# A change to a kernel

A Trainium2 kernel in raw Bass. Each change is traced through the code before it is run; then its result is given, and at the end why.

## The inputs

The reference program's inputs, by name, type and shape:

~~~text
L0_attn_x: float32 [2, 2048, 128]
L0_attn_W_in: float32 [512, 128]
L0_attn_conv_w: float32 [256, 1, 4]
L0_attn_conv_b: float32 [256]
L0_attn_W_x: float32 [96, 256]
L0_attn_W_dt: float32 [256, 64]
L0_attn_b_dt: float32 [256]
L0_attn_A_log: float32 [256, 16]
L0_attn_W_out: float32 [128, 256]
L0_ffn_Wg: float32 [8, 128, 512]
L0_ffn_Wu: float32 [8, 128, 512]
L0_ffn_Wd: float32 [8, 512, 128]
L0_c: float32 [2, 128]
L0_wmod: float32 [128, 768]
~~~

## The kernel

This version passes the check below.

~~~python
from contextlib import ExitStack
import concourse.bass as bass
from concourse import mybir
F32 = mybir.dt.float32
F32R = mybir.dt.float32r
ALU = mybir.AluOpType
ACT = mybir.ActivationFunctionType
P = 128
B, S, H = 2, 2048, 128
D, N, R, K = 256, 16, 64, 4
NE, F = 8, 512
L = 512
NC = B * S // L
CB = S // L
HALVES = D // P
PAIRS = N // 2
UNITS = PAIRS * HALVES
TB = L // P
FB = F // P
NB = NE * FB
PARTS = 4
BLOCKS = NB // PARTS
SLOTS = 8
EPS = 1e-5
EXP_LN = "natural_log_exp_and_others"
MISC_PRE, MISC_POST = 6, 4
MISC = MISC_PRE + MISC_POST
def is_first(c):
    return isinstance(c, int) and c == 0
def build(nc, x, w_in, cols_in, w_x, w_dt, a_log, w_out, w_gu, w_d, c_t, w_mod, out, bc_dram):
    with ExitStack() as ctx:
        def sb(name, shape, dt=F32):
            return ctx.enter_context(nc.sbuf_tensor(name, shape, dt))
        def bank(name):
            return ctx.enter_context(nc.psum_tensor(name, [P, 512], F32))
        def sem(name):
            return ctx.enter_context(nc.semaphore(name))
        gu_hi = sb("gu_hi", [P, NE, 2, F], F32R)
        gu_lo = sb("gu_lo", [P, NE, 2, F], F32R)
        wd = sb("wd", [P, NB, H])
        w_in_sb = sb("w_in_sb", [P, 2 * D])
        w_x_sb = sb("w_x_sb", [P, HALVES, R + 2 * N])
        w_dt_sb = sb("w_dt_sb", [R, D])
        w_out_ga = sb("w_out_ga", [P, B, HALVES, H])
        cols = sb("cols", [P, HALVES, K + 2])
        a_neg = sb("a_neg", [P, HALVES, N])
        ident = sb("ident", [P, P])
        c_sb = sb("c_sb", [P, B])
        sc = sb("sc", [P, B])
        mod_sb = sb("mod_sb", [P, B, 6])
        gb_sign = sb("gb_sign", [P, B])
        minus_half = sb("minus_half", [P, TB])
        tok_z = sb("tok_z", [P, 2, L])
        tok, tok2 = (tok_z[:, k].rearrange("p (t h) -> p t h", t=TB) for k in range(2))
        ln_in = sb("ln_in", [P, 2, TB, 6])
        ln_mv = sb("ln_mv", [P, 2, TB, 2])
        ln_ve = sb("ln_ve", [P, 2, TB])
        ln_rstd = sb("ln_rstd", [P, 2, TB])
        h1 = sb("h1", [P, L])
        xs_ext = sb("xs_ext", [P, HALVES, K - 1 + L])
        halo = sb("halo", [P, CB + 1, HALVES, K - 1])
        xc = sb("xc", [P, HALVES, L])
        x_dbl = sb("x_dbl", [P, L])
        log_part = sb("log_part", [P, HALVES, L])
        delta = sb("delta", [P, HALVES, L])
        du = sb("du", [P, HALVES, L])
        ring = sb("ring", [P, SLOTS, 2, L])
        b_tile = sb("b_tile", [P, 2, 2, L])
        c_tile = sb("c_tile", [P, 4, 2, L])
        carry = sb("carry", [P, CB + 1, HALVES, N])
        y = sb("y", [P, HALVES, L])
        gate = sb("gate", [P, HALVES, L])
        x1 = sb("x1", [P, 2, TB, H])
        h2 = sb("h2", [P, L])
        h2_hi = sb("h2_hi", [P, L], F32R)
        h2_lo = sb("h2_lo", [P, L], F32R)
        p_tile = sb("p_tile", [P, BLOCKS, L])
        sc_wide, ga_row, ga_sign, w_out_sb = (p_tile[:, k, 0:2 * P].rearrange("p (b h) -> p b h", b=2) for k in range(4))
        f_t = xs_ext[:, 0, 0:L]
        g_bank = [bank("g0"), bank("g1")]
        u_bank = [bank("u0"), bank("u1")]
        acc = bank("acc")
        dbu_bank = [bank("dbu0"), bank("dbu1")]
        misc = bank("misc")
        small_in, gu_in, wd_in = sem("small_in"), sem("gu_in"), sem("wd_in")
        dve_set, act_set, pe_set, pool_set = sem("dve_set"), sem("act_set"), sem("pe_set"), sem("pool_set")
        hi_done, lo_done = sem("hi_done"), sem("lo_done")
        x_loaded, xres_loaded, out_stored, bc_stored = sem("x_loaded"), sem("xres_loaded"), sem("out_stored"), sem("bc_stored")
        b_loaded = [sem(f"b_loaded{i}") for i in range(2)]
        c_loaded = [sem(f"c_loaded{i}") for i in range(4)]
        bc_seen = sem("bc_seen")
        misc_filled, misc_drained = sem("misc_filled"), sem("misc_drained")
        ln_step = [sem("ln1_step"), sem("ln2_step")]
        ln_ready = [sem("ln1_ready"), sem("ln2_ready")]
        xn_ready = [sem("xn1_ready"), sem("xn2_ready")]
        h1_ready, xs_ready, halo_in, conv_step, conv_done, xc_ready = (
            sem("h1_ready"), sem("xs_ready"), sem("halo_in"), sem("conv_step"), sem("conv_done"), sem("xc_ready"))
        xdbl_ready, z_ready, sp_step, sp_ready, delta_ready, du_ready = (
            sem("xdbl_ready"), sem("z_ready"), sem("sp_step"), sem("sp_ready"), sem("delta_ready"), sem("du_ready"))
        exp_done, dbu_done, scan_step, scan_done, pool_step, unit_reduced = (
            sem("exp_done"), sem("dbu_done"), sem("scan_step"), sem("scan_done"), sem("pool_step"), sem("unit_reduced"))
        gate_ready, r_ready, x1_ready, h2_full, h2_step, h2_ready = (
            sem("gate_ready"), sem("r_ready"), sem("x1_ready"), sem("h2_full"), sem("h2_step"), sem("h2_ready"))
        g_ready, u_ready, silu_done, p_ready, acc_ready, ft_ready, ft_turned, out_ready = (
            sem("g_ready"), sem("u_ready"), sem("silu_done"), sem("p_ready"), sem("acc_ready"), sem("ft_ready"),
            sem("ft_turned"), sem("out_ready"))
        def chunk_rows(t, c):
            return t[bass.ts(c, P), :]
        def misc_pre(i, k):
            return k if isinstance(i, int) and i < 0 else MISC_PRE + MISC * i + 2 + k
        def misc_post(i, k):
            last = 0 if isinstance(i, int) and i == NC - 1 else MISC_PRE
            return MISC_PRE + MISC * i + k + (last if k >= 2 else 0)
        block = ctx.enter_context(nc.Block())
        @block.sync
        def _(sp):
            def load_x(c):
                if not is_first(c):
                    sp.wait_ge(delta_ready, HALVES * c)
                sp.dma_start(tok_z[:, 0], chunk_rows(x, c)).then_inc(x_loaded, 16)
            def load_residual(c, stored):
                if stored is not None:
                    sp.wait_ge(out_stored, stored)
                sp.dma_start(x1[:, c % 2].rearrange("p t h -> p (t h)"), chunk_rows(x, c)).then_inc(xres_loaded, 16)
            def store_bc(c):
                sp.wait_ge(xdbl_ready, c + 1)
                sp.dma_start(bc_dram[bass.ts(c, 2 * N), :], x_dbl[R:R + 2 * N, :]).then_inc(bc_stored, 16)
            def load_pair(c, j):
                if j == 0:
                    sp.wait_ge(bc_stored, 16 * (c + 1))
                    sp.sem_inc(bc_seen, 1)
                def rows(first):
                    return bc_dram[bass.ds(2 * N * c + first + 2 * j, 2), :].partition_broadcast(P)
                if not (is_first(c) and j < 2):
                    sp.wait_ge(dbu_done, 2 * N * c + 4 * (j - 1))
                sp.dma_start(b_tile[:, j % 2], rows(0)).then_inc(b_loaded[j % 2], 16)
                if not (is_first(c) and j < 4):
                    sp.wait_ge(unit_reduced, UNITS * c + 2 * (j - 3))
                sp.dma_start(c_tile[:, j % 4], rows(N)).then_inc(c_loaded[j % 4], 16)
            def store_out(c):
                sp.wait_ge(out_ready, c + 1)
                sp.dma_start(chunk_rows(out, c), x1[:, c % 2].rearrange("p t h -> p (t h)")).then_inc(out_stored, 16)
            load_x(0)
            for dst, src in ((c_sb, c_t), (w_in_sb, w_in), (cols, cols_in), (w_x_sb, w_x), (w_dt_sb, w_dt),
                             (a_neg, a_log)):
                sp.dma_start(dst[:], src).then_inc(small_in, 16)
            sp.dma_start(w_out_sb, w_out).then_inc(small_in, 16)
            sp.dma_start(b_tile[:].rearrange("p a b l -> p (a b l)")[:, 0:6 * H], w_mod).then_inc(small_in, 16)
            for e in range(NE):
                sp.dma_start(ring[:, e], w_gu[:, e]).then_inc(gu_in, 16)
                sp.wait_ge(gu_in, 16 * (e + 1))
            load_residual(0, None)
            sp.dma_start(wd[:], w_d).then_inc(wd_in, 16)
            store_bc(0)
            sp.wait_ge(pe_set, 2)
            load_pair(0, 0)
            load_pair(0, 1)
            def body(i, pre=True, late=True):
                if pre:
                    load_x(i + 1)
                load_pair(i, 2)
                load_pair(i, 3)
                if late:
                    store_out(i - 2)
                    load_residual(i, 16 * (i - 1))
                load_pair(i, 4)
                load_pair(i, 5)
                if pre:
                    store_bc(i + 1)
                load_pair(i, 6)
                load_pair(i, 7)
                if pre:
                    load_pair(i + 1, 0)
                    load_pair(i + 1, 1)
            body(0, late=False)
            load_residual(1, None)
            body(1, late=False)
            with sp.Fori(2, NC - 1) as i:
                body(i)
            body(NC - 1, pre=False)
            store_out(NC - 2)
            store_out(NC - 1)
            sp.wait_ge(out_stored, 16 * NC)
            sp.wait_ge(bc_stored, 16 * NC)
        @block.tensor
        def _(pe):
            def use_misc(k):
                if not is_first(k):
                    pe.wait_ge(misc_drained, k)
            def turn(dst, src, s_done):
                for t in range(TB):
                    last = nc.tensor.transpose(dst(t), src(t), ident[:])
                last.then_inc(s_done, 1)
            def pre_turn(c, k):
                use_misc(k)
                pe.wait_ge(xn_ready[0], c + 1)
                turn(lambda t: misc[:, t * P:(t + 1) * P], lambda t: tok[:, t, :], misc_filled)
            def in_proj(c, k, block_):
                use_misc(k)
                pe.wait_ge(h1_ready, c + 1)
                nc.tensor.matmul(misc[:], w_in_sb[:, block_ * P:(block_ + 1) * P], h1[:], start=True,
                                 stop=True).then_inc(misc_filled, 1)
            def x_proj(c, k):
                use_misc(k)
                pe.wait_ge(xc_ready, 2 * c + 2)
                for hf in range(HALVES):
                    last = nc.tensor.matmul(misc[0:R + 2 * N, :], w_x_sb[:, hf, :], xc[:, hf, :],
                                            start=(hf == 0), stop=(hf == 1))
                last.then_inc(misc_filled, 1)
            def dt_proj(c, k, hf):
                use_misc(k)
                pe.wait_ge(xdbl_ready, c + 1)
                nc.tensor.matmul(misc[:], w_dt_sb[:, hf * P:(hf + 1) * P], x_dbl[0:R, :], start=True,
                                 stop=True).then_inc(misc_filled, 1)
            def out_proj(c, k):
                use_misc(k)
                pe.wait_ge(r_ready, 2 * c + 2)
                for t in range(TB):
                    for hf in range(HALVES):
                        r_t = gate[:, hf, :].rearrange("p (q t) -> p t q", t=TB)[:, t, :]
                        last = nc.tensor.matmul(misc[:, t * P:(t + 1) * P], r_t, w_out_ga[:, c // CB, hf, :],
                                                start=(hf == 0), stop=(hf == 1))
                last.then_inc(misc_filled, 1)
            def post_turn(c, k):
                use_misc(k)
                pe.wait_ge(xn_ready[1], c + 1)
                turn(lambda t: misc[:, t * P:(t + 1) * P], lambda t: tok2[:, t, :], misc_filled)
            def gate_up(c, b):
                e, f = b // FB, (b % FB) * P
                if b == 0:
                    pe.wait_ge(h2_ready, c + 1)
                for which, to, used, s_done in ((0, g_bank, silu_done, g_ready), (1, u_bank, p_ready, u_ready)):
                    if b % BLOCKS >= 2:
                        pe.wait_ge(used, NB * c + b - 1)
                    w_hi, w_lo = gu_hi[:, e, which, f:f + P], gu_lo[:, e, which, f:f + P]
                    nc.tensor.matmul(to[b % 2][:], w_hi, h2_hi[:], start=True, stop=False)
                    nc.tensor.matmul(to[b % 2][:], w_hi, h2_lo[:], start=False, stop=False)
                    nc.tensor.matmul(to[b % 2][:], w_lo, h2_hi[:], start=False, stop=True).then_inc(s_done, 1)
            def down(c, b):
                pe.wait_ge(p_ready, NB * c + b + 1)
                last = nc.tensor.matmul(acc[:], wd[:, b, :], p_tile[:, b % BLOCKS, :], start=(b == 0),
                                        stop=(b == NB - 1))
                if b == NB - 1:
                    last.then_inc(acc_ready, 1)
            def ffn_tail(c):
                pe.wait_ge(ft_ready, c + 1)
                turn(lambda t: acc[:, t * P:(t + 1) * P],
                     lambda t: f_t.rearrange("p (q t) -> p t q", t=TB)[:, t, :], ft_turned)
            pe.wait_ge(small_in, 16 * 8)
            pe.wait_ge(act_set, 1)
            w_mod_sb = b_tile[:].rearrange("p a b l -> p (a b l)")[:, 0:6 * H]
            for k in range(6):
                last = nc.tensor.matmul(acc[:, B * k:B * k + B], w_mod_sb[:, k * H:(k + 1) * H], sc[:], start=True,
                                        stop=True)
            last.then_inc(pe_set, 1)
            pe.wait_ge(dve_set, 4)
            for b in range(B):
                last = nc.tensor.matmul(u_bank[0][:, b * H:(b + 1) * H], sc_wide[:, b, :],
                                        w_mod_sb[:, 2 * H:3 * H], start=True, stop=True)
            last.then_inc(pe_set, 1)
            pe.wait_ge(pool_set, 2)
            pre_turn(0, 0)
            in_proj(0, 1, 0)
            in_proj(0, 2, 1)
            x_proj(0, 3)
            dt_proj(0, 4, 0)
            dt_proj(0, 5, 1)
            def body(i, pre=True, ffn=True, tail=True):
                tasks = {}
                if tail:
                    tasks[0, 1] = lambda: ffn_tail(i - 2)
                tasks[0, -1] = lambda: in_proj(i, misc_post(i, 0), 2)
                tasks[0, 2] = lambda: in_proj(i, misc_post(i, 1), 3)
                if pre:
                    tasks[0, 4] = lambda: pre_turn(i + 1, misc_pre(i, 0))
                    tasks[0, 6] = lambda: in_proj(i + 1, misc_pre(i, 1), 0)
                    tasks[0, 7] = lambda: in_proj(i + 1, misc_pre(i, 2), 1)
                    tasks[1, 4] = lambda: x_proj(i + 1, misc_pre(i, 3))
                    tasks[1, 6] = lambda: dt_proj(i + 1, misc_pre(i, 4), 0)
                    tasks[1, 8] = lambda: dt_proj(i + 1, misc_pre(i, 5), 1)
                tasks[3, 7] = lambda: out_proj(i, misc_post(i, 2))
                tasks[3, 14] = lambda: post_turn(i, misc_post(i, 3))
                for part in range(PARTS):
                    for k in range(-1, 2 * BLOCKS):
                        if ffn and k >= 0:
                            (gate_up if k < BLOCKS else down)(i - 1, part * BLOCKS + k % BLOCKS)
                        if (part, k) in tasks:
                            tasks[part, k]()
            body(0, ffn=False, tail=False)
            pe.wait_ge(lo_done, NE)
            pe.wait_ge(wd_in, 16)
            body(1, tail=False)
            with pe.Fori(2, NC - 1) as i:
                body(i)
            body(NC - 1, pre=False)
            for part in range(PARTS):
                for k in range(2 * BLOCKS):
                    (gate_up if k < BLOCKS else down)(NC - 1, part * BLOCKS + k % BLOCKS)
                    if (part, k) == (0, 1):
                        ffn_tail(NC - 2)
            ffn_tail(NC - 1)
        @block.scalar
        def _(act):
            def turned(c, k, which, dst, s_done):
                act.wait_ge(misc_filled, k + 1)
                b = c // CB
                nc.scalar.activation(dst[:].rearrange("p (q t) -> p t q", t=TB),
                                     misc[:].rearrange("p (t q) -> p t q", t=TB), ACT.Identity,
                                     scale=mod_sb[:, b, which + 1:which + 2],
                                     bias=mod_sb[:, b, which:which + 1]).then_inc(s_done, 1)
                act.wait_ge(s_done, c + 1)
                act.sem_inc(misc_drained, 1)
            def pre_h(c, k):
                turned(c, k, 0, h1, h1_ready)
            def post_h(c, k):
                if not is_first(c):
                    act.wait_ge(h2_ready, c)
                turned(c, k, 3, h2, h2_full)
            def take_xs(c, k, hf):
                act.wait_ge(misc_filled, k + 1)
                if not is_first(c):
                    act.wait_ge(conv_done, HALVES * c)
                nc.scalar.activation(xs_ext[:, hf, K - 1:], misc[:], ACT.Copy).then_inc(xs_ready, 1)
                act.wait_ge(xs_ready, HALVES * c + hf + 1)
                act.sem_inc(misc_drained, 1)
            def silu_xc(c, hf):
                act.wait_ge(conv_done, HALVES * c + hf + 1)
                nc.scalar.activation(xc[:, hf, :], xc[:, hf, :], ACT.Silu).then_inc(xc_ready, 1)
            def take_xdbl(c, k):
                act.wait_ge(misc_filled, k + 1)
                if not is_first(c):
                    act.wait_ge(bc_stored, 16 * c)
                nc.scalar.activation(x_dbl[0:R + 2 * N, :], misc[0:R + 2 * N, :], ACT.Copy).then_inc(xdbl_ready, 1)
                act.wait_ge(xdbl_ready, c + 1)
                act.sem_inc(misc_drained, 1)
            def take_z(c, k, hf):
                act.wait_ge(misc_filled, k + 1)
                bias = cols[:, hf, K + 1:K + 2]
                nc.scalar.activation(tok_z[:, hf, :], misc[:], ACT.Identity, bias=bias)
                if not is_first(c):
                    act.wait_ge(delta_ready, HALVES * c)
                nc.scalar.activation(log_part[:, hf, :], misc[:], ACT.Abs, bias=bias).then_inc(z_ready, 1)
                act.wait_ge(z_ready, HALVES * c + hf + 1)
                act.sem_inc(misc_drained, 1)
            def softplus(c):
                act.wait_ge(z_ready, HALVES * (c + 1))
                for hf in range(HALVES):
                    nc.scalar.activation(log_part[:, hf, :], log_part[:, hf, :], ACT.Exp, scale=-1.0).then_inc(sp_step, 1)
                for hf in range(HALVES):
                    act.wait_ge(sp_step, HALVES * c + hf + 1)
                    nc.scalar.activation(log_part[:, hf, :], log_part[:, hf, :], ACT.Ln, bias=1.0).then_inc(sp_ready, 1)
            def exps(c, first, last_):
                for u in range(first, last_ + 1):
                    j, hf = u // HALVES, u % HALVES
                    act.wait_ge(delta_ready, HALVES * c + HALVES)
                    if is_first(c) and u < SLOTS:
                        act.wait_ge(lo_done, u + 1)
                    else:
                        act.wait_ge(unit_reduced, UNITS * c + u - SLOTS + 1)
                    for m in range(2):
                        n = 2 * j + m
                        last = nc.scalar.activation(ring[:, u % SLOTS, m, :], delta[:, hf, :], ACT.Exp,
                                                    scale=a_neg[:, hf, n:n + 1])
                    last.then_inc(exp_done, 1)
            def silu_gate(c, k, hf):
                act.wait_ge(misc_filled, k + 1)
                nc.scalar.activation(gate[:, hf, :], misc[:], ACT.Silu).then_inc(gate_ready, 1)
                act.wait_ge(gate_ready, HALVES * c + hf + 1)
                act.sem_inc(misc_drained, 1)
            def silu_g(c, b):
                act.wait_ge(g_ready, NB * c + b + 1)
                nc.scalar.activation(p_tile[:, b % BLOCKS, :], g_bank[b % 2][:], ACT.Silu).then_inc(silu_done, 1)
            def ffn_out(c):
                act.wait_ge(acc_ready, c + 1)
                nc.scalar.activation(f_t, acc[:], ACT.Identity, scale=mod_sb[:, c // CB, 5:6]).then_inc(ft_ready, 1)
            act.wait_ge(small_in, 16 * 8)
            nc.scalar.activation(sc[:], c_sb[:], ACT.Silu).then_inc(act_set, 1)
            nc.scalar.activation(a_neg[:], a_neg[:], ACT.Exp).then_inc(act_set, 1)
            act.wait_ge(act_set, 2)
            nc.scalar.activation(a_neg[:], a_neg[:], ACT.Copy, scale=-1.0).then_inc(act_set, 1)
            for e in range(NE):
                act.wait_ge(gu_in, 16 * (e + 1))
                nc.scalar.activation(gu_hi[:, e], ring[:, e], ACT.Copy).then_inc(hi_done, 1)
            act.wait_ge(dve_set, 10)
            act.wait_ge(act_set, 3)
            pre_h(0, 0)
            take_xs(0, 1, 0)
            take_xs(0, 2, 1)
            silu_xc(0, 0)
            silu_xc(0, 1)
            take_xdbl(0, 3)
            take_z(0, 4, 0)
            take_z(0, 5, 1)
            nc.scalar.preload_act_table_set(EXP_LN)
            softplus(0)
            exps(0, 0, 7)
            def body(i, pre=True, ffn=True):
                for part in range(PARTS):
                    if part in (1, 2) or (part == 3 and pre):
                        nc.scalar.preload_act_table_set(EXP_LN)
                    if part == 1:
                        exps(i, 8, 12)
                    if part == 2:
                        exps(i, 13, 15)
                        if pre:
                            softplus(i + 1)
                    if part == 3 and pre:
                        exps(i + 1, 0, 3)
                    nc.scalar.preload_act_table(ACT.Silu)
                    behind = {}
                    if part == 0:
                        behind[-1] = lambda: silu_gate(i, misc_post(i, 0), 0)
                        behind[2] = lambda: silu_gate(i, misc_post(i, 1), 1)
                        if pre:
                            behind[4] = lambda: pre_h(i + 1, misc_pre(i, 0))
                            behind[6] = lambda: take_xs(i + 1, misc_pre(i, 1), 0)
                            behind[7] = lambda: take_xs(i + 1, misc_pre(i, 2), 1)
                    if part == 1 and pre:
                        behind[0] = lambda: silu_xc(i + 1, 0)
                        behind[1] = lambda: silu_xc(i + 1, 1)
                        behind[4] = lambda: take_xdbl(i + 1, misc_pre(i, 3))
                        behind[6] = lambda: take_z(i + 1, misc_pre(i, 4), 0)
                        behind[7] = lambda: take_z(i + 1, misc_pre(i, 5), 1)
                    for k in range(-1, BLOCKS):
                        if ffn and k >= 0:
                            silu_g(i - 1, part * BLOCKS + k)
                        if k in behind:
                            behind[k]()
                if pre:
                    nc.scalar.preload_act_table_set(EXP_LN)
                    exps(i + 1, 4, 7)
                post_h(i, misc_post(i, 3))
                if ffn:
                    ffn_out(i - 1)
            body(0, ffn=False)
            with act.Fori(1, NC - 1) as i:
                body(i)
            body(NC - 1, pre=False)
            for b in range(NB):
                silu_g(NC - 1, b)
            ffn_out(NC - 1)
        @block.vector
        def _(dve):
            def norm_stats(which, c, src):
                step, base = ln_step[which], 4 * c
                stats, mv = ln_in[:, which], ln_mv[:, which]
                for t in range(TB):
                    last = nc.vector.bn_stats(stats[:, t, :], src(t))
                last.then_inc(step, 1)
                dve.wait_ge(step, base + 1)
                dve.sem_inc(step, 1)
                for t in range(TB):
                    last = nc.vector.bn_aggr(mv[:, t, :], stats[:, t, :])
                last.then_inc(step, 1)
                dve.wait_ge(step, base + 3)
                nc.vector.tensor_scalar(ln_ve[:, which, :], mv[:, :, 1], EPS, None, ALU.add).then_inc(step, 1)
            def norm_apply(which, c, src, dst):
                dve.wait_ge(ln_ready[which], c + 1)
                for t in range(TB):
                    last = nc.vector.tensor_scalar(dst(t), src(t), ln_mv[:, which, t, 0:1],
                                                   ln_rstd[:, which, t:t + 1], ALU.subtract, ALU.mult)
                last.then_inc(xn_ready[which], 1)
            def pre_stats(c):
                dve.wait_ge(x_loaded, 16 * (c + 1))
                norm_stats(0, c, lambda t: tok[:, t, :])
            def pre_apply(c):
                norm_apply(0, c, lambda t: tok[:, t, :], lambda t: tok[:, t, :])
            def conv(c, hf):
                n_step, n_halo = (K - 1) * (HALVES * c + hf), 2 * (HALVES * c + hf)
                nc.vector.tensor_copy(xs_ext[:, hf, 0:K - 1], halo[:, c % CB, hf, :]).then_inc(halo_in, 1)
                dve.wait_ge(halo_in, n_halo + 1)
                dve.wait_ge(xs_ready, HALVES * c + hf + 1)
                nc.vector.tensor_copy(halo[:, c % CB + 1, hf, :], xs_ext[:, hf, L:]).then_inc(halo_in, 1)
                nc.vector.tensor_scalar(xc[:, hf, :], xs_ext[:, hf, K - 1:], cols[:, hf, K - 1:K], cols[:, hf, K:K + 1],
                                        ALU.mult, ALU.add).then_inc(conv_step, 1)
                for k in range(K - 1):
                    dve.wait_ge(conv_step, n_step + k + 1)
                    nc.vector.scalar_tensor_tensor(out=xc[:, hf, :], in0=xs_ext[:, hf, k:k + L],
                                                   scalar=cols[:, hf, k:k + 1], in1=xc[:, hf, :], op0=ALU.mult,
                                                   op1=ALU.add).then_inc(conv_step if k < K - 2 else conv_done, 1)
                dve.wait_ge(halo_in, n_halo + 2)
                dve.wait_ge(conv_done, HALVES * c + hf + 1)
            def finish_delta(c, hf):
                if hf == 0 and not is_first(c):
                    dve.wait_ge(exp_done, UNITS * c)
                dve.wait_ge(sp_ready, HALVES * c + hf + 1)
                nc.vector.scalar_tensor_tensor(out=delta[:, hf, :], in0=tok_z[:, hf, :], scalar=0.0,
                                               in1=log_part[:, hf, :], op0=ALU.max,
                                               op1=ALU.add).then_inc(delta_ready, 1)
            def take_du(c, hf):
                dve.wait_ge(delta_ready, HALVES * c + hf + 1)
                nc.vector.tensor_tensor(du[:, hf, :], delta[:, hf, :], xc[:, hf, :], ALU.mult).then_inc(du_ready, 1)
            def dbu(c, j, hf, m):
                if m == 0:
                    dve.wait_ge(b_loaded[j % 2], 16 * (PAIRS // 2 * c + j // 2 + 1))
                    dve.wait_ge(du_ready, HALVES * c + HALVES)
                if not (is_first(c) and j == 0 and hf == 0):
                    dve.wait_ge(scan_step, 2 * N * c + 2 * (HALVES * j + hf) + m - 1)
                nc.vector.tensor_tensor(dbu_bank[m][:], du[:, hf, :], b_tile[:, j % 2, m, :],
                                        ALU.mult).then_inc(dbu_done, 1)
            def scan(c, j, hf, m):
                u = HALVES * j + hf
                if m == 0:
                    dve.wait_ge(exp_done, UNITS * c + u + 1)
                dve.wait_ge(dbu_done, 2 * N * c + 2 * u + m + 1)
                n = 2 * j + m
                h = ring[:, u % SLOTS, m, :]
                nc.vector.tensor_tensor_scan(h, h, dbu_bank[m][:], carry[:, c % CB, hf, n:n + 1], ALU.mult,
                                             ALU.add).then_inc(scan_step, 1)
            def keep_carry(c, j, hf):
                u = HALVES * j + hf
                dve.wait_ge(scan_step, 2 * N * c + 2 * u + 2)
                nc.vector.tensor_copy(carry[:, c % CB + 1, hf, 2 * j:2 * j + 2],
                                      ring[:, u % SLOTS, :, L - 1]).then_inc(scan_done, 1)
            def times_u(c, b):
                dve.wait_ge(silu_done, NB * c + b + 1)
                dve.wait_ge(u_ready, NB * c + b + 1)
                p = p_tile[:, b % BLOCKS, :]
                nc.vector.tensor_tensor(p, u_bank[b % 2][:], p, ALU.mult).then_inc(p_ready, 1)
            def gated(c):
                dve.wait_ge(gate_ready, HALVES * (c + 1))
                dve.wait_ge(unit_reduced, UNITS * (c + 1))
                for hf in range(HALVES):
                    nc.vector.tensor_tensor(gate[:, hf, :], gate[:, hf, :], y[:, hf, :], ALU.mult).then_inc(r_ready, 1)
            def residual(c, k):
                dve.wait_ge(misc_filled, k + 1)
                dve.wait_ge(xres_loaded, 16 * (c + 1))
                t = x1[:, c % 2].rearrange("p t h -> p (t h)")
                nc.vector.tensor_tensor(t, misc[:], t, ALU.add).then_inc(x1_ready, 1)
                dve.wait_ge(x1_ready, c + 1)
                dve.sem_inc(misc_drained, 1)
            def post_stats(c):
                norm_stats(1, c, lambda t: x1[:, c % 2, t, :])
            def post_apply(c):
                norm_apply(1, c, lambda t: x1[:, c % 2, t, :], lambda t: tok2[:, t, :])
            def split_h2(c):
                dve.wait_ge(h2_full, c + 1)
                nc.vector.tensor_copy(h2_hi[:], h2[:]).then_inc(h2_step, 1)
                dve.wait_ge(h2_step, c + 1)
                nc.vector.tensor_tensor(h2_lo[:], h2[:], h2_hi[:].bitcast(F32), ALU.subtract).then_inc(h2_ready, 1)
            def add_ffn(c):
                dve.wait_ge(ft_turned, c + 1)
                t = x1[:, c % 2].rearrange("p t h -> p (t h)")
                nc.vector.tensor_tensor(t, acc[:], t, ALU.add).then_inc(out_ready, 1)
            nc.vector.memset(halo[:], 0.0).then_inc(dve_set, 1)
            nc.vector.memset(carry[:], 0.0).then_inc(dve_set, 1)
            nc.vector.memset(sc_wide, 1.0).then_inc(dve_set, 1)
            dve.wait_ge(act_set, 1)
            dve.wait_ge(dve_set, 3)
            for b in range(B):
                last = nc.vector.tensor_scalar(sc_wide[:, b, :], sc_wide[:, b, :], sc[:, b:b + 1], None, ALU.mult)
            last.then_inc(dve_set, 1)
            pre_stats(0)
            pre_apply(0)
            dve.wait_ge(pe_set, 1)
            nc.vector.tensor_copy(mod_sb[:], acc[:, 0:6 * B].rearrange("p (k b) -> p b k", b=B)).then_inc(dve_set, 1)
            dve.wait_ge(dve_set, 5)
            for k in (1, 4):
                last = nc.vector.tensor_scalar(mod_sb[:, :, k], mod_sb[:, :, k], 1.0, None, ALU.add)
            last.then_inc(dve_set, 1)
            def clamp(v, sign, count):
                nc.vector.tensor_scalar(sign, v, 0.0, 2.0, ALU.is_ge, ALU.mult).then_inc(dve_set, 1)
                dve.wait_ge(dve_set, count + 1)
                nc.vector.tensor_scalar(sign, sign, -1.0, None, ALU.add).then_inc(dve_set, 1)
                dve.wait_ge(dve_set, count + 2)
                nc.vector.tensor_tensor(v, v, sign, ALU.mult).then_inc(dve_set, 1)
                dve.wait_ge(dve_set, count + 3)
                nc.vector.scalar_tensor_tensor(out=v, in0=v, scalar=0.25, in1=sign, op0=ALU.max,
                                               op1=ALU.mult).then_inc(dve_set, 1)
                dve.wait_ge(dve_set, count + 4)
            clamp(mod_sb[:, :, 5], gb_sign[:], 6)
            dve.wait_ge(pe_set, 2)
            nc.vector.tensor_copy(ga_row, u_bank[0][:, 0:B * H].rearrange("p (b h) -> p b h", b=B)).then_inc(dve_set, 1)
            dve.wait_ge(dve_set, 11)
            clamp(ga_row, ga_sign, 11)
            for b in range(B):
                for hf in range(HALVES):
                    last = nc.vector.tensor_tensor(w_out_ga[:, b, hf, :], w_out_sb[:, hf, :], ga_row[:, b, :], ALU.mult)
            last.then_inc(dve_set, 1)
            dve.wait_ge(dve_set, 16)
            conv(0, 0)
            conv(0, 1)
            for hf in range(HALVES):
                finish_delta(0, hf)
                take_du(0, hf)
            late = []
            def keep_late():
                if late:
                    keep_carry(*late.pop())
            def unit(c, u, *between):
                j, hf = u // HALVES, u % HALVES
                own = [lambda: dbu(c, j, hf, 0), lambda: dbu(c, j, hf, 1), lambda: scan(c, j, hf, 0),
                       lambda: scan(c, j, hf, 1)]
                for k, step in enumerate(own):
                    step()
                    if k == 0:
                        keep_late()
                    if k >= len(own) - len(between) and between[k - len(own) + len(between)]:
                        between[k - len(own) + len(between)]()
                late.append((c, j, hf))
            for u in range(4):
                unit(0, u)
            keep_late()
            def body(i, pre=True, ffn=True, tail=True):
                blocks = iter(range(NB))
                def mults(n):
                    return [lambda b=next(blocks): times_u(i - 1, b) for _ in range(n)] if ffn else []
                def now(steps):
                    for step in steps:
                        step()
                if pre:
                    pre_stats(i + 1)
                unit(i, 4, *mults(2))
                if tail:
                    add_ffn(i - 2)
                if pre:
                    pre_apply(i + 1)
                now(mults(2))
                unit(i, 5, *mults(3))
                now(mults(1))
                if pre:
                    conv(i + 1, 0)
                unit(i, 6)
                if pre:
                    conv(i + 1, 1)
                unit(i, 7, *mults(3))
                unit(i, 8, *mults(3))
                unit(i, 9, *mults(2))
                unit(i, 10)
                unit(i, 11)
                unit(i, 12)
                unit(i, 13, *mults(4))
                unit(i, 14, *mults(4))
                if pre:
                    finish_delta(i + 1, 0)
                    finish_delta(i + 1, 1)
                unit(i, 15)
                keep_late()
                if pre:
                    take_du(i + 1, 0)
                    take_du(i + 1, 1)
                    dve.wait_ge(scan_done, UNITS * (i + 1))
                    unit(i + 1, 0)
                    unit(i + 1, 1, *mults(4))
                else:
                    now(mults(4))
                if pre:
                    unit(i + 1, 2, *mults(2))
                else:
                    now(mults(2))
                gated(i)
                now(mults(2))
                residual(i, misc_post(i, 2))
                post_stats(i)
                if pre:
                    unit(i + 1, 3, lambda: post_apply(i), None, None)
                    keep_late()
                else:
                    post_apply(i)
                split_h2(i)
            body(0, ffn=False, tail=False)
            body(1, tail=False)
            with dve.Fori(2, NC - 1) as i:
                body(i)
            body(NC - 1, pre=False)
            add_ffn(NC - 2)
            for b in range(NB):
                times_u(NC - 1, b)
            add_ffn(NC - 1)
        @block.gpsimd
        def _(pool):
            def rstd(which, c):
                pool.wait_ge(ln_step[which], 4 * (c + 1))
                nc.gpsimd.tensor_tensor(ln_rstd[:, which, :], ln_ve[:, which, :], minus_half[:],
                                        ALU.pow).then_inc(ln_ready[which], 1)
            def reduce_unit(c, u):
                j, hf = u // HALVES, u % HALVES
                step = 2 * (UNITS * c + u)
                pool.wait_ge(scan_done, UNITS * c + u + 1)
                if hf == 0:
                    pool.wait_ge(c_loaded[j % 4], 16 * (PAIRS // 4 * c + j // 4 + 1))
                hc = ring[:, u % SLOTS]
                nc.gpsimd.tensor_tensor(hc, hc, c_tile[:, j % 4], ALU.mult).then_inc(pool_step, 1)
                pool.wait_ge(pool_step, step + 1)
                nc.gpsimd.tensor_tensor(hc[:, 0, :], hc[:, 0, :], hc[:, 1, :], ALU.add).then_inc(pool_step, 1)
                if j == 0:
                    return
                pool.wait_ge(pool_step, step + 2)
                if j == 1:
                    if hf == 0 and not is_first(c):
                        pool.wait_ge(r_ready, HALVES * c)
                    so_far = ring[:, (u - HALVES) % SLOTS, 0, :]
                else:
                    pool.wait_ge(unit_reduced, UNITS * c + u - 1)
                    so_far = y[:, hf, :]
                nc.gpsimd.tensor_tensor(y[:, hf, :], so_far, hc[:, 0, :], ALU.add).then_inc(unit_reduced, 1)
                if (j, hf) == (1, 1):
                    pool.wait_ge(unit_reduced, UNITS * c + 2)
                    pool.sem_inc(unit_reduced, 2)
            nc.gpsimd.memset(minus_half[:], -0.5).then_inc(pool_set, 1)
            nc.gpsimd.memset(ident[:], 0.0).then_inc(pool_set, 1)
            pool.wait_ge(pool_set, 2)
            nc.gpsimd.affine_select(out=ident[:], in_=ident[:], compare_op=ALU.not_equal, fill=1.0, base=0,
                                    pattern=[[-1, P]], channel_multiplier=1).then_inc(pool_set, 1)
            rstd(0, 0)
            for e in range(NE):
                pool.wait_ge(hi_done, e + 1)
                nc.gpsimd.tensor_tensor(gu_lo[:, e], ring[:, e], gu_hi[:, e].bitcast(F32),
                                        ALU.subtract).then_inc(lo_done, 1)
            for u in range(4):
                reduce_unit(0, u)
            def body(i, pre=True):
                if pre:
                    rstd(0, i + 1)
                for u in range(4, UNITS):
                    reduce_unit(i, u)
                if pre:
                    reduce_unit(i + 1, 0)
                    reduce_unit(i + 1, 1)
                rstd(1, i)
                if pre:
                    reduce_unit(i + 1, 2)
                    reduce_unit(i + 1, 3)
            with pool.Fori(0, NC - 1) as i:
                body(i)
            body(NC - 1, pre=False)
def kernel(**inputs):
    import numpy as np
    import concourse.bacc as bacc
    from concourse.bass_utils import run_bass_kernel_spmd
    a = {k: np.asarray(v) for k, v in inputs.items()}
    def halves(t):
        return t.reshape(HALVES, P, -1).transpose(1, 0, 2)
    cols = np.concatenate([halves(a["L0_attn_conv_w"].reshape(D, K)), halves(a["L0_attn_conv_b"].reshape(D, 1)),
                           halves(a["L0_attn_b_dt"].reshape(D, 1))], axis=2)
    gu = np.stack([a["L0_ffn_Wg"], a["L0_ffn_Wu"]], axis=2)
    arrays = {
        "x": a["L0_attn_x"].reshape(NC * P, TB * H),
        "w_in": a["L0_attn_W_in"].T,
        "cols": cols,
        "w_x": halves(a["L0_attn_W_x"].T),
        "w_dt": a["L0_attn_W_dt"].T,
        "a_log": halves(a["L0_attn_A_log"]),
        "w_out": halves(a["L0_attn_W_out"].T),
        "w_gu": gu.transpose(1, 0, 2, 3),
        "w_d": a["L0_ffn_Wd"].reshape(NB, P, H).transpose(1, 0, 2),
        "c_t": a["L0_c"].T,
        "w_mod": a["L0_wmod"],
    }
    arrays = {k: np.ascontiguousarray(v) for k, v in arrays.items()}
    nc = bacc.Bacc("TRN2", target_bir_lowering=False, num_devices=1)
    t = {k: nc.dram_tensor("in_" + k, v.shape, F32, kind="ExternalInput").ap() for k, v in arrays.items()}
    out = nc.dram_tensor("out_tokens", (NC * P, TB * H), F32, kind="ExternalOutput").ap()
    bc_dram = nc.dram_tensor("bc_rows", (NC * 2 * N, L), F32, kind="Internal").ap()
    build(nc, t["x"], t["w_in"], t["cols"], t["w_x"], t["w_dt"], t["a_log"], t["w_out"], t["w_gu"],
          t["w_d"], t["c_t"], t["w_mod"], out, bc_dram)
    r = run_bass_kernel_spmd(nc, [{"in_" + k: v for k, v in arrays.items()}], core_ids=[0])
    return r.results[0]["out_tokens"].reshape(B, S, H)
~~~

## The check

Each version is built for the chip and then run in the instruction-level simulator with its race detector on. The run must end, and the outputs must be finite and agree with the reference within bounds. A version can fail by a data race, a semaphore race, a deadlock, NaN or inf, wrong values, a read of memory that it has not written, or a refusal by the build. The simulator fills memory that was never written with NaN and refuses most reads of bytes that still belong to an earlier tile.

## Change 1, to the kernel above

~~~diff
--- before.py
+++ after.py
@@ -82,7 +82,8 @@
         acc = bank("acc")
         dbu_bank = [bank("dbu0"), bank("dbu1")]
         misc = bank("misc")
-        small_in, gu_in, wd_in = sem("small_in"), sem("gu_in"), sem("wd_in")
+        small_in, wd_in = sem("small_in"), sem("wd_in")
+        gu_in = [sem(f"gu_in{k}") for k in range(NE // 2)]
         dve_set, act_set, pe_set, pool_set = sem("dve_set"), sem("act_set"), sem("pe_set"), sem("pool_set")
         hi_done, lo_done = sem("hi_done"), sem("lo_done")
         x_loaded, xres_loaded, out_stored, bc_stored = sem("x_loaded"), sem("xres_loaded"), sem("out_stored"), sem("bc_stored")
@@ -90,6 +91,7 @@
         c_loaded = [sem(f"c_loaded{i}") for i in range(4)]
         bc_seen = sem("bc_seen")
         misc_filled, misc_drained = sem("misc_filled"), sem("misc_drained")
+        hc_ready = sem("hc_ready")
         ln_step = [sem("ln1_step"), sem("ln2_step")]
         ln_ready = [sem("ln1_ready"), sem("ln2_ready")]
         xn_ready = [sem("xn1_ready"), sem("xn2_ready")]
@@ -146,9 +148,8 @@
                 sp.dma_start(dst[:], src).then_inc(small_in, 16)
             sp.dma_start(w_out_sb, w_out).then_inc(small_in, 16)
             sp.dma_start(b_tile[:].rearrange("p a b l -> p (a b l)")[:, 0:6 * H], w_mod).then_inc(small_in, 16)
-            for e in range(NE):
-                sp.dma_start(ring[:, e], w_gu[:, e]).then_inc(gu_in, 16)
-                sp.wait_ge(gu_in, 16 * (e + 1))
+            for k in range(NE // 2):
+                sp.dma_start(ring[:, 2 * k:2 * k + 2], w_gu[:, 2 * k:2 * k + 2]).then_inc(gu_in[k], 16)
             load_residual(0, None)
             sp.dma_start(wd[:], w_d).then_inc(wd_in, 16)
             store_bc(0)
@@ -184,6 +185,12 @@
             sp.wait_ge(bc_stored, 16 * NC)
         @block.tensor
         def _(pe):
+            def add_unit(u):
+                pe.wait_ge(hc_ready, u + 1)
+                for m in range(2):
+                    last = nc.tensor.matmul(g_bank[u % HALVES][:], ident[:], ring[:, u % SLOTS, m, :],
+                                            start=(u < HALVES and m == 0), stop=(u >= UNITS - HALVES and m == 1))
+                last.then_inc(unit_reduced, 1)
             def use_misc(k):
                 if not is_first(k):
                     pe.wait_ge(misc_drained, k)
@@ -265,6 +272,8 @@
             x_proj(0, 3)
             dt_proj(0, 4, 0)
             dt_proj(0, 5, 1)
+            for u in range(4):
+                add_unit(u)
             def body(i, pre=True, ffn=True, tail=True):
                 tasks = {}
                 if tail:
@@ -286,6 +295,8 @@
                             (gate_up if k < BLOCKS else down)(i - 1, part * BLOCKS + k % BLOCKS)
                         if (part, k) in tasks:
                             tasks[part, k]()
+                        if is_first(i) and part < 3 and k > 0 and k % 4 == 3:
+                            add_unit(4 * part + 4 + k // 4)
             body(0, ffn=False, tail=False)
             pe.wait_ge(lo_done, NE)
             pe.wait_ge(wd_in, 16)
@@ -378,9 +389,6 @@
             nc.scalar.activation(a_neg[:], a_neg[:], ACT.Exp).then_inc(act_set, 1)
             act.wait_ge(act_set, 2)
             nc.scalar.activation(a_neg[:], a_neg[:], ACT.Copy, scale=-1.0).then_inc(act_set, 1)
-            for e in range(NE):
-                act.wait_ge(gu_in, 16 * (e + 1))
-                nc.scalar.activation(gu_hi[:, e], ring[:, e], ACT.Copy).then_inc(hi_done, 1)
             act.wait_ge(dve_set, 10)
             act.wait_ge(act_set, 3)
             pre_h(0, 0)
@@ -521,7 +529,8 @@
                 dve.wait_ge(gate_ready, HALVES * (c + 1))
                 dve.wait_ge(unit_reduced, UNITS * (c + 1))
                 for hf in range(HALVES):
-                    nc.vector.tensor_tensor(gate[:, hf, :], gate[:, hf, :], y[:, hf, :], ALU.mult).then_inc(r_ready, 1)
+                    y_hf = g_bank[hf][:] if is_first(c) else y[:, hf, :]
+                    nc.vector.tensor_tensor(gate[:, hf, :], gate[:, hf, :], y_hf, ALU.mult).then_inc(r_ready, 1)
             def residual(c, k):
                 dve.wait_ge(misc_filled, k + 1)
                 dve.wait_ge(xres_loaded, 16 * (c + 1))
@@ -578,8 +587,15 @@
                     last = nc.vector.tensor_tensor(w_out_ga[:, b, hf, :], w_out_sb[:, hf, :], ga_row[:, b, :], ALU.mult)
             last.then_inc(dve_set, 1)
             dve.wait_ge(dve_set, 16)
+            def take_hi(first, last_):
+                for e in range(first, last_ + 1):
+                    if e % 2 == 0:
+                        dve.wait_ge(gu_in[e // 2], 16)
+                    nc.vector.tensor_copy(gu_hi[:, e], ring[:, e]).then_inc(hi_done, 1)
+            take_hi(0, 3)
             conv(0, 0)
             conv(0, 1)
+            take_hi(4, 7)
             for hf in range(HALVES):
                 finish_delta(0, hf)
                 take_du(0, hf)
@@ -675,11 +691,14 @@
                                         ALU.pow).then_inc(ln_ready[which], 1)
             def reduce_unit(c, u):
                 j, hf = u // HALVES, u % HALVES
-                step = 2 * (UNITS * c + u)
+                step = 2 * (UNITS * (c - 1) + u)
                 pool.wait_ge(scan_done, UNITS * c + u + 1)
                 if hf == 0:
                     pool.wait_ge(c_loaded[j % 4], 16 * (PAIRS // 4 * c + j // 4 + 1))
                 hc = ring[:, u % SLOTS]
+                if is_first(c):
+                    nc.gpsimd.tensor_tensor(hc, hc, c_tile[:, j % 4], ALU.mult).then_inc(hc_ready, 1)
+                    return
                 nc.gpsimd.tensor_tensor(hc, hc, c_tile[:, j % 4], ALU.mult).then_inc(pool_step, 1)
                 pool.wait_ge(pool_step, step + 1)
                 nc.gpsimd.tensor_tensor(hc[:, 0, :], hc[:, 0, :], hc[:, 1, :], ALU.add).then_inc(pool_step, 1)
@@ -687,7 +706,7 @@
                     return
                 pool.wait_ge(pool_step, step + 2)
                 if j == 1:
-                    if hf == 0 and not is_first(c):
+                    if hf == 0:
                         pool.wait_ge(r_ready, HALVES * c)
                     so_far = ring[:, (u - HALVES) % SLOTS, 0, :]
                 else:
@@ -721,7 +740,8 @@
                 if pre:
                     reduce_unit(i + 1, 2)
                     reduce_unit(i + 1, 3)
-            with pool.Fori(0, NC - 1) as i:
+            body(0)
+            with pool.Fori(1, NC - 1) as i:
                 body(i)
             body(NC - 1, pre=False)
 def kernel(**inputs):
~~~

### Trace

1. Hunks in order.
 - `gu_in` becomes four semaphores; `hc_ready` is new.
 - SP loads w_gu in four DMAs of two ring slots each and no longer waits between them.
 - PE gains `add_unit`: ident times ring into `g_bank[u % 2]`, with an increment of `unit_reduced`. Four calls stand before `body(0)` and twelve inside it.
 - ACT loses the `gu_hi` copies and their `gu_in` waits.
 - DVE's `gated(0)` reads `g_bank`; DVE gains `take_hi`.
 - Pool: chunk 0 does only the multiply, with `hc_ready`; `step` is rebased by one chunk; the `r_ready` test loses `not is_first(c)`; `body(0)` is peeled out of the loop.

2. Weight loads. DMA k fills slots 2k and 2k+1 from experts 2k and 2k+1: `[P,2,2,512]` on both sides, 8 KiB per partition. Each semaphore has one DMA, so 16 means landed; the Trainium skill's DMA page warns that in-flight DMAs sharing one semaphore let early engine completions fill a count, and that cannot occur here. Did the removed SP waits protect a later DMA? `load_residual(0, None)` and wd write buffers not used before, and `load_pair(0, 0)` still follows `sp.wait_ge(pe_set, 2)`. Nothing depended on them.

3. `gu_hi` writer. The removed ACT block carried waits on `gu_in`. DVE now waits `gu_in[e // 2]` at even e, and odd e follows on the same queue. Pool reads `ring[:, e]` and `gu_hi[:, e]` after `hi_done` e+1. ACT overwrites slot u only after `lo_done` u+1, which covers Pool's read and, through `hi_done`, DVE's. PE reads `gu_hi` after `lo_done` 8. A DVE copy into F32R is the form already used for `h2_hi`.

4. Can the new place of `take_hi` stall start-up? `take_hi(0, 3)` needs only DMAs. `take_hi(4, 7)` follows `conv(0, 1)`, which needs `xs_ready` 2 from ACT, then PE, then `xn_ready`, then Pool's `rstd(0, 0)`. That rstd stands before Pool's `lo_done` loop. ACT reaches `exps(0, 0, 7)` only after `softplus(0)`, and Pool's loop then completes. There is no cycle.

5. `add_unit` operands. ident is F32 `[128,128]`, moving `ring[:, slot, m, :]` is `[128,512]` F32, and the output is one 2 KiB bank. ident was written before rstd on Pool, and PE has used it in `pre_turn(0, 0)` before any `add_unit`. Start is set for (u=0, m=0) in g0 and (u=1, m=0) in g1, stop for u=14 and 15 at m=1. Each bank holds one group, and misc groups in between are in another bank, so `first_mm` clearing, which covers one bank by the PSUM page, does not touch them. The result is the sum over all 16 states per half.

6. Which units run? `k > 0 and k % 4 == 3` gives k = 3, 7, 11, 15. Part 0: units 4 to 7; part 1: 8 to 11; part 2: 12 to 15. With 0 to 3 before the body, that is 16 increments, the same total as Pool's 1+1+2+12 per chunk. `is_first(i)` is false for a loop register.

7. Slot reuse. `exps(0, 8)` waits `unit_reduced` 1, which is unit 0's last matmul, so PE has read slot 0. `exps(1, 0)` waits 9, unit 8. PE's matmuls complete in program order, so the counts name units. c_tile: `load_pair(0, 4)` waits 2, units 0 and 1; `load_pair(1, 0)` waits 10, units 8 and 9. Pool's reads precede `hc_ready`, which precedes those matmuls.

8. Two engines now increment `unit_reduced`. Can Pool's chunk 1 increments mix with PE's? The first is `reduce_unit(1, 2)`, behind `pool.wait_ge(r_ready, HALVES * c)` = 2. r_ready comes from `gated(0)`, which waits 16. All PE increments are in before 17. Unit (1, 3) follows on the same queue, then the wait for 18 and +2 gives 20.

9. Deadlock in `body(0)`, where PE now blocks.
 - `add_unit(4)` (part 0, k=3) needs `scan_done` 5, kept inside unit 5 after `pre_apply(1)`; that needs Pool's rstd(0, 1), issued before its unit 4. `pre_turn(1)` comes later on PE and is not needed yet.
 - `add_unit(5)` (k=7) needs DVE's unit 6, after `conv(1, 0)`, which needs the in_proj of k=6. It is earlier on PE. Tasks at k=7 also precede the add, so `conv(1, 1)` is served before `add_unit(6)` at k=11.
 - `add_unit(7)` needs unit 8's first dbu: the b_tile load of `load_pair(0, 4)`, and before it `dbu_done` 12. Both are met.

10. Part 1. `add_unit(8)` needs `exps(0, 8)`, released by count 1. `exps(0, 12)` needs 5, which is `add_unit(4)`. `x_proj(1)` at k=4 follows `add_unit(8)`, whose pair 4 is loaded before SP's `store_bc(1)`. `add_unit(11)` needs pair 6, after `store_bc(1)`, hence x_proj, which is already issued. Pair 6 waits `unit_reduced` 6 and pair 7 waits 8: units 5 and 7.

11. Part 2. `exps(0, 13..15)` wait 6 to 8. `add_unit(14)` needs unit 15's first dbu, after `finish_delta(1, ...)`, which needs `softplus(1)` on ACT following those exps and the `take_z` calls of part 1; dt_proj is issued by k=8 of part 1. `add_unit(15)` needs the `keep_late()` after unit 15. Part 3's out_proj then waits `r_ready` 2; DVE's units (1, 0..2) use exps(1, 0..3), which wait 9 to 12. All are met.

12. The bank handover. `gated(0)` has one PSUM input and one SBUF input, legal on VectorE. The next PE write to g0/g1 is `gate_up(0, 0)` in `body(1)`, with no `silu_done` wait at b=0 and 1. Does it race with DVE's read? PE itself waited `r_ready` 2 in `out_proj(0)`, and `h2_ready` 1 too. That closes it.

13. `pool_step`: chunk 1, unit 0 gives step 0; the last chunk 0 instruction does not touch it, so wait 1 fits. Chunk 2 gives 32, after 16 units of two. Pool runs `body(0)`, then 1 to 6, then 7. y is first written in chunk 1 and first read by DVE in `gated(1)`.

14. Weighing: counts, bank groups and queue order all close. The riskiest new access is the reuse of `g_bank` as an accumulator, closed by `pe.wait_ge(r_ready, 2 * c + 2)`; next is the shared `unit_reduced`, closed by Pool's `r_ready` wait. The forecast is a pass.

Verdict before the run: it passes the check (chance of passing: 88 in 100).

### Result

The version passed the check.

## Why change 1 passed

A near version failed with a data race:

~~~text
RaceCondition: Single-core race (core 0)
WRITE(c_tile) without proper synchronization with prior op READ(c_tile) which is Pool instruction #28, but this WRITE is only synchronized with Pool instructions through #27. The current op is SDMA packets on HWDGE queue of SP (qSPDynamicHW) engines 0,1,2,3,4,5,6,7,8,9,10,11,12,13,14,15 (#35 on engine 0).
Prior Instruction I-5056 :  PL TensorTensor wait:S[scan_done]>=10 out=[dt.float32@ring_set+1024:[[8192, 128], [1, 1024]]] in=[dt.float32@ring_set+1024:[[8192, 128], [1, 1024]], dt.float32@c_tile_set:[[4096, 128], [1, 1024]]] op=AluOpType.mult  update:S[hc_ready]++1
[cut]
~~~

From that version to this one:

~~~diff
--- before.py
+++ after.py
@@ -296,5 +296,5 @@
                         if (part, k) in tasks:
                             tasks[part, k]()
-                        if is_first(i) and part < 3 and k % 4 == 3:
+                        if is_first(i) and part < 3 and k > 0 and k % 4 == 3:
                             add_unit(4 * part + 4 + k // 4)
             body(0, ffn=False, tail=False)
~~~

The change holds only if `unit_reduced` rises once per unit. `add_unit` sits in `for k in range(-1, 2 * BLOCKS)`, and Python gives `-1 % 4 == 3` and `-1 // 4 == -1`. The line that keeps it right is `if is_first(i) and part < 3 and k > 0 and k % 4 == 3:`, which leaves k = 3, 7, 11, 15: units 4 to 15 once each.

The near version lacks `k > 0`, so k = -1 repeats units 3, 7 and 11. By its second unit 7, `unit_reduced` is 10. `load_pair(1, 0)` waits for 10 before rewriting `c_tile[:, 0]`, so that wait no longer covers units 8 and 9. SP is still ordered behind unit 8: `store_bc(1)` follows `x_proj(1)`, which PE issues after `add_unit(8)`. Unit 9 stays uncovered.

The message matches: the prior read is the Pool multiply with `scan_done>=10`, unit 9, on c_tile slot 0, and the write is ordered only through Pool #27. That #27 is unit 8 is likely; the text is cut. The repeats would also add units 3, 7 and 11 twice into `g_bank[1]`; not run to a result. The rule, one increment per unit behind a counted wait, comes from the code.

On a chip. No chip run of this version is shown, and a pass in the simulator leaves that open.

The trace in hindsight. The forecast was right. Steps 6 and 7 decided it: k = 3, 7, 11, 15 gives twelve increments, sixteen with units 0 to 3, and `load_pair(1, 0)` waiting 10 then means units 8 and 9. Recounted, 16 + 2 * (0 - 3) = 10 and the slot is 4 % 4 = 0. Step 6 tested the guard's outcome without saying that k = -1 also satisfies `k % 4 == 3`.



The pass settles, for the simulator, the shared counter of step 8, the blocking order of steps 9 to 11 and the bank handover of step 12.

To carry over. When a step is placed in a loop that starts at -1 by a test such as `k % 4 == 3`, evaluate the test at the negative trip, and recount every wait on the semaphore which that step increments.
